# A change to a kernel

A Trainium2 kernel in raw Bass for eight cores. Each change is traced through the code before it is run; then its result is given, and at the end why.

## The inputs

From the reference program:

~~~python
kernel_name = 'mk_prb_d1_jaxref_2048_1448e3'
def setup_inputs(seed: int = 0):
    np.random.seed(seed)
    _w = jnp.asarray
    def _L0_attn_setup():
        import jax, jax.numpy as jnp
        import numpy as np
        B, T, D, S = (8, 4096, 2048, 64)
        key = jax.random.key(seed)
        ks = jax.random.split(key, 7)
        sd_in = 1.0 / np.sqrt(D)
        sd_s = 1.0 / np.sqrt(S)
        x = jax.random.normal(ks[0], (B, T, D), jnp.float32)
        Wa = jax.random.uniform(ks[1], (S, D), jnp.float32, -sd_in, sd_in)
        ba = jax.random.uniform(ks[2], (S,), jnp.float32, -sd_in, sd_in)
        Wb = jax.random.uniform(ks[3], (S, D), jnp.float32, -sd_in, sd_in)
        bb = jax.random.uniform(ks[4], (S,), jnp.float32, -sd_in, sd_in)
        Wout = jax.random.uniform(ks[5], (D, S), jnp.float32, -sd_s, sd_s)
        bout = jax.random.uniform(ks[6], (D,), jnp.float32, -sd_s, sd_s)
        return {'x': x, 'Wa': Wa, 'ba': ba, 'Wb': Wb, 'bb': bb, 'Wout': Wout, 'bout': bout}
    _L0_attn_in = _L0_attn_setup()
    def _L0_ffn_setup():
        import jax, jax.numpy as jnp
        import numpy as np
        B, S, D_IN, D_OUT = (4, 2048, 2048, 2048)
        EPS = 1e-10
        key = jax.random.key(seed)
        kx, kw, kb = jax.random.split(key, 3)
        x = jax.random.normal(kx, (B, S, D_IN), dtype=jnp.float32)
        weight = jax.random.normal(kw, (D_OUT, D_IN), dtype=jnp.float32) * 0.02
        bias = jax.random.normal(kb, (D_OUT,), dtype=jnp.float32) * 0.02
        return {'x': x, 'weight': weight, 'bias': bias}
    _L0_ffn_in = _L0_ffn_setup()
    _d = {
        "L0_attn_x": _L0_attn_in["x"],
        "L0_attn_Wa": _L0_attn_in["Wa"],
        "L0_attn_ba": _L0_attn_in["ba"],
        "L0_attn_Wb": _L0_attn_in["Wb"],
        "L0_attn_bb": _L0_attn_in["bb"],
        "L0_attn_Wout": _L0_attn_in["Wout"],
        "L0_attn_bout": _L0_attn_in["bout"],
        "L0_ffn_weight": _L0_ffn_in["weight"],
        "L0_ffn_bias": _L0_ffn_in["bias"],
    }
    _x0 = _d["L0_attn_x"]
    _d["L0_attn_x"] = jax.random.normal(jax.random.fold_in(jax.random.key(seed), 1), (8, 4096, 2048), dtype=_x0.dtype)
    del _x0
    return _d
~~~

## The kernel

This version passes the check below.

~~~python
import numpy as np
from contextlib import ExitStack
import concourse.bass as bass
import concourse.mybir as mybir
from concourse.bass_utils import run_bass_kernel_spmd
F32 = mybir.dt.float32
BF16 = mybir.dt.bfloat16
F16 = mybir.dt.float16
I32 = mybir.dt.int32
I16 = mybir.dt.int16
AF = mybir.ActivationFunctionType
OP = mybir.AluOpType
AX = mybir.AxisListType
T, D, S = 4096, 2048, 64
TT = 128
NT = T // TT
NCH = D // 128
NQ = 4
QW = D // NQ
NBANK = 6
NP = NT // 2
HD = D // 2
HC = NCH // 2
NSX = 6
MAGIC = 0x5F3759DF
INV_WN = 1.0 / (D * D)
EPS_W = 1e-10
EPS_LN = 1e-5
ABS_ACT = [c for c in range(NCH - 1) if c % 2 == 0]
ABS_DVE = [c for c in range(NCH - 1) if c % 2 == 1]
N_AA = len(ABS_ACT) + 2
N_AD = len(ABS_DVE) + 2
RND_DVE = [0, 4, 8, 12, 15]
RND_ACT = [c for c in range(NCH) if c not in RND_DVE]
PLAIN = ([(1, 2)] + [(0, q) for q in range(NQ)] + [(1, 0), (1, 1), (1, 3)]
         + [(2, q) for q in range(NQ)] + [(3, 2), (3, 3), (3, 0), (3, 1)])
NPL = len(PLAIN)
NFIRST = 7
PBANK = [6] + [i % NBANK for i in range(NPL - 1)]
SLOTS = [("X", "A11", "B11", None, 0, 0), ("Z", "A12", "B21", "ha0", 0, 0),
         ("X", "S2", "T2", None, 1, 0), ("Y", "S3", "T3", None, 1, 1),
         ("X", "S1", "T1", "hb1", 1, 1), ("Y", "A22", "T4", "hb0", 1, 0),
         ("X", "S4", "B22", "hd", 0, 1)]
NSL = 2 * len(SLOTS)
def unit_no(p, k):
    return NPL + NSL * (p - 2) + k + 1
def last_use(t):
    if t < 4:
        return 1 + max(i for i, (tt, _) in enumerate(PLAIN) if tt == t)
    return unit_no(t // 2, 3 if t % 2 == 0 else 11)
ORD = list(range(6)) + [t for n in range(3, NP) for t in (2 * n + 1, 2 * n)]
POS = {t: i for i, t in enumerate(ORD)}
TURNED = 6
def build():
    nc = bass.Bass("TRN2", target_bir_lowering=False)
    x_d = nc.dram_tensor("x", [T, D], F32, kind="ExternalInput").ap()
    wt_d = nc.dram_tensor("wt", [D, D], F32, kind="ExternalInput").ap()
    wab_d = nc.dram_tensor("wab", [128, NCH * 128], F32, kind="ExternalInput").ap()
    bab_d = nc.dram_tensor("bab", [128, 1], F32, kind="ExternalInput").ap()
    wo_d = nc.dram_tensor("wo", [S, D], F32, kind="ExternalInput").ap()
    bo_d = nc.dram_tensor("bo", [1, D], F32, kind="ExternalInput").ap()
    bi_d = nc.dram_tensor("bi", [1, D], F32, kind="ExternalInput").ap()
    idn_d = nc.dram_tensor("idn", [128, 128], F16, kind="ExternalInput").ap()
    y_d = nc.dram_tensor("y", [T, D], F32, kind="ExternalOutput").ap()
    with ExitStack() as est:
        e = est.enter_context
        def sb(name, shape, dt):
            return e(nc.sbuf_tensor(name, shape, dt))
        def sem(name):
            return e(nc.semaphore(name))
        wbuf = sb("wbuf", [128, NCH * D], F32)
        wab = sb("wab_s", [128, NCH * 128], BF16)
        wocv = sb("wocv", [65, D], BF16)
        sx = sb("sx", [128, NSX * D], F32)
        xnT = sb("xnT", [128, 4 * D], F16)
        hA = sb("hA", [65, 4 * TT], BF16)
        hD = sb("hD", [128, 2 * TT], BF16)
        sa = sb("sa", [64, 2 * TT], F32)
        sb0 = sb("sb0", [64, 2 * TT], F32)
        hs = sb("hs", [64, 2 * TT], F32)
        h_in = sb("h_in", [64, 1], F32)
        bab = sb("bab_s", [128, 1], F32)
        sidn = sb("sidn", [128, 128], F16)
        ones = sb("ones", [128, 128], F32)
        acc = sb("acc", [128, N_AA + N_AD], F32)
        tot = sb("tot", [128, 1], F32)
        scl = sb("scl", [128, 1], F32)
        inv = sb("inv", [128, 1], F32)
        ninv = sb("ninv", [128, 1], F32)
        bst = sb("bst", [128, 2 * 24], F32)
        mv = sb("mv", [128, 4 * 2], F32)
        msq = sb("msq", [128, 2], F32)
        uu = sb("uu", [128, 2], F32)
        yr = sb("yr", [128, 4], F32)
        p1r = sb("p1r", [128, 4], F32)
        nmr = sb("nmr", [128, 4], F32)
        magic = sb("magic", [128, 2], I32)
        two_i = sb("two_i", [128, 2], I32)
        shi = sb("shi", [128, 2], I32)
        pu = e(nc.psum_tensor("pu", [128, NBANK * QW], F32))
        pt = e(nc.psum_tensor("pt", [128, QW], F32))
        pab = e(nc.psum_tensor("pab", [128, 512], F32))
        s_x = [sem(f"s_x{i}") for i in range(NSX)]
        s_st = [sem(f"s_st{i}") for i in range(NSX)]
        s_w = [sem(f"s_w{c}") for c in range(NCH)]
        s_wl = sem("s_wl")
        s_idn = sem("s_idn")
        s_bab = sem("s_bab")
        s_bo = sem("s_bo")
        s_bi = sem("s_bi")
        s_wabl = sem("s_wabl")
        s_wol = sem("s_wol")
        s_wo2 = sem("s_wo2")
        s_brow = sem("s_brow")
        s_ms = sem("s_ms")
        s_aa = sem("s_aa")
        s_ad = sem("s_ad")
        s_sum = sem("s_sum")
        s_inv = sem("s_inv")
        s_hrow = sem("s_hrow")
        s_rnd = sem("s_rnd")
        s_rnv = sem("s_rnv")
        s_tern = sem("s_tern")
        s_T = sem("s_T")
        s_S = sem("s_S")
        s_mv = sem("s_mv")
        s_stats = sem("s_stats")
        s_xnb = sem("s_xnb")
        s_tr = sem("s_tr")
        s_xnT = sem("s_xnT")
        s_dt = sem("s_dt")
        s_ab = sem("s_ab")
        s_tanh = sem("s_tanh")
        s_scan = sem("s_scan")
        s_hsb = sem("s_hsb")
        s_unit = sem("s_unit")
        s_ev = sem("s_ev")
        s_v = sem("s_v")
        block = e(nc.Block())
        ptr = pt[:, :].bitcast(F16)
        def wslot(c):
            return wbuf[:, c * D:(c + 1) * D]
        wh = wbuf[:, :].bitcast(F16)
        def wpart(c, lo, hi):
            return wh[:, 2 * D * c + lo:2 * D * c + hi]
        def wpair(c, lo, hi):
            return wh[:, 2 * D * c:2 * D * (c + 2)].rearrange(
                "p (c w) -> p c w", c=2)[:, :, lo:hi]
        wint = xnT[:, 3 * D:4 * D].bitcast(I16)
        wo2 = wpart(5, HD, D).bitcast(BF16)
        xnb = wpair(6, HD, D)
        def xs(t, lo=0, hi=D):
            return sx[:, (t % NSX) * D + lo:(t % NSX) * D + hi]
        def xT(t, lo=0, hi=D):
            return xnT[:, (t % 4) * D + lo:(t % 4) * D + hi]
        def bank(b):
            if b == NBANK:
                return pt[:, :]
            return pu[:, b * QW:(b + 1) * QW]
        def sfac(n, i):
            c = {1: 0, 2: 1, 3: 2, 4: 3 + n % 2}[i]
            return wpart(c, HD, D)
        def left(p, name, c):
            if name == "A11":
                return xT(2 * p, 128 * c, 128 * (c + 1))
            if name == "A12":
                return xT(2 * p, HD + 128 * c, HD + 128 * (c + 1))
            if name == "A22":
                return xT(2 * p + 1, HD + 128 * c, HD + 128 * (c + 1))
            return sfac(p, int(name[1]))[:, 128 * c:128 * (c + 1)]
        def right(name, c, h):
            slot, lo = {"B11": (0, 0), "B21": (HC, 0), "B22": (HC, HD),
                        "T1": (0, D), "T2": (0, D + HD),
                        "T3": (HC, D), "T4": (HC, D + HD)}[name]
            return wpart(slot + c, lo + h * QW, lo + (h + 1) * QW)
        def slot_bank(p, k):
            x0, z0 = (0, 4) if p % 2 == 0 else (4, 0)
            return {"X": x0, "Y": 2, "Z": z0}[SLOTS[k // 2][0]] + k % 2
        def target(p, k):
            _, _, _, _, tile, half = SLOTS[k // 2]
            return 2 * p + tile, half * HD + (k % 2) * QW
        @block.sync
        def _(sync):
            def load(t):
                if t >= NSX:
                    sync.wait_ge(s_st[t % NSX], 32 * (t // NSX))
                sync.dma_start(out=xs(t), in_=x_d[TT * t:TT * (t + 1), :]
                               ).then_inc(s_x[t % NSX], 16)
            def store(t, lo, hi, evicted, inc=16):
                sync.wait_ge(s_ev, evicted)
                sync.dma_start(out=y_d[TT * t:TT * (t + 1), lo:hi], in_=xs(t, lo, hi)
                               ).then_inc(s_st[t % NSX], 16)
            def turn(t):
                sync.wait_ge(s_xnb, POS[t] + 1)
                sync.wait_ge(s_unit, last_use(t - 4))
                for half in range(2):
                    sync.dma_start_transpose(
                        out=xT(t, half * HD, (half + 1) * HD).rearrange(
                            "p (c w) -> p c w", c=HC),
                        in_=xnb[:, half, :]).then_inc(s_dt, 16)
            load(0)
            load(1)
            for c in range(NCH - 1):
                sync.dma_start(out=wslot(c),
                               in_=wt_d[128 * c:128 * (c + 1), :]
                               ).then_inc(s_w[c], 16)
            c = NCH - 1
            sync.dma_start(out=wbuf[:, c * D:c * D + HD],
                           in_=wt_d[128 * c:128 * (c + 1), 0:HD]).then_inc(s_w[c], 16)
            sync.dma_start(out=wbuf[:, c * D + HD:(c + 1) * D],
                           in_=wt_d[128 * c:128 * (c + 1), HD:D]).then_inc(s_wl, 16)
            load(2)
            load(3)
            sync.wait_ge(s_brow, 1)
            load(4)
            load(5)
            for t in range(4):
                store(t, 0, HD, last_use(t))
                store(t, HD, D, last_use(t))
                if t == 1:
                    load(7)
                    load(6)
            turn(7)
            for p in range(2, NP):
                n, m = p + 1, p + 2
                a, b = 2 * p, 2 * p + 1
                if m < NP:
                    load(2 * m + 1)
                if n < NP:
                    turn(2 * n)
                if m < NP:
                    load(2 * m)
                store(a, 0, HD, unit_no(p, 3))
                store(b, HD, D, unit_no(p, 9))
                if m < NP:
                    turn(2 * m + 1)
                store(b, 0, HD, unit_no(p, 11))
                if p + 1 < NP:
                    store(a, HD, D, unit_no(p, 13))
                else:
                    store(a, HD, HD + QW, unit_no(p, 12))
                    store(a, HD + QW, D, unit_no(p, 13))
            for i in range(NSX):
                tiles = len(range(i, NT, NSX))
                more = 16 if i == (NT - 2) % NSX else 0
                sync.wait_ge(s_st[i], 32 * tiles + more)
        @block.scalar
        def _(scalar):
            scalar.dma_start(out=sidn[:, :], in_=idn_d[:, :]).then_inc(s_idn, 16)
            scalar.dma_start(out=bab[:, :], in_=bab_d[:, :]).then_inc(s_bab, 16)
            scalar.dma_start(out=xs(4)[64:65, :], in_=bo_d[:, :]).then_inc(s_bo, 16)
            scalar.dma_start(out=xs(5)[64:65, :], in_=bi_d[:, :]).then_inc(s_bi, 16)
            def norm(t):
                scalar.wait_ge(s_stats, POS[t] + 1 if t >= TURNED or t in (2, 3) else
                               t // 2 * 2 + 2)
                if t == 3:
                    scalar.wait_ge(s_tern, NCH + 1)
                elif 4 <= t < TURNED:
                    scalar.wait_ge(s_unit, last_use(t - 4))
                i = t % 4
                if t < TURNED:
                    scalar.activation(xT(t), xs(t), AF.Identity, bias=nmr[:, i:i + 1],
                                      scale=yr[:, i:i + 1]).then_inc(s_xnb, 1)
                    return
                if POS[t] == TURNED:
                    scalar.wait_ge(s_T, 8)
                    scalar.wait_ge(s_unit, 14)
                else:
                    scalar.wait_ge(s_dt, 32 * (POS[t] - TURNED))
                two = xs(t).rearrange("p (h w) -> p h w", h=2)
                scalar.activation(xnb, two, AF.Identity, bias=nmr[:, i:i + 1],
                                  scale=yr[:, i:i + 1]).then_inc(s_xnb, 1)
            def resid(t):
                scalar.wait_ge(s_xnb, POS[t] + 1)
                i = t % 4
                scalar.activation(xs(t), xs(t), AF.Identity, bias=nmr[:, i:i + 1],
                                  scale=p1r[:, i:i + 1]).then_inc(s_v, 1)
            def evict_T(t, half):
                scalar.wait_ge(s_tr, 2 * POS[t] + half + 1)
                scalar.copy(xT(t, half * HD, (half + 1) * HD), ptr
                            ).then_inc(s_xnT, 1)
            def gates(n):
                scalar.wait_ge(s_ab, n + 1)
                if n >= 1:
                    scalar.wait_ge(s_scan, n)
                scalar.activation(sa[:, :], pab[0:64, 0:2 * TT], AF.Tanh,
                                  bias=bab[0:64, :])
                scalar.activation(sb0[:, :], pab[64:128, 0:2 * TT], AF.Tanh,
                                  bias=bab[64:128, :]).then_inc(s_tanh, 1)
            def states(n):
                scalar.wait_ge(s_scan, n + 1)
                if n >= 2:
                    scalar.wait_ge(s_unit, 8 * (n - 1) if n < 4 else
                                   unit_no(n - 2, NSL - 1))
                i = n % 2
                if n >= 2:
                    scalar.activation(hD[0:64, i * TT:(i + 1) * TT], hs[:, 0:TT],
                                      AF.Identity, bias=0.0, scale=inv[0:64, :])
                    scalar.activation(hD[64:128, i * TT:(i + 1) * TT], hs[:, TT:2 * TT],
                                      AF.Identity, bias=0.0, scale=ninv[0:64, :])
                scalar.activation(hA[0:64, 2 * i * TT:2 * (i + 1) * TT], hs[:, :],
                                  AF.Identity, bias=0.0, scale=inv[0:64, :]
                                  ).then_inc(s_hsb, 1)
            def absum(c, i, lo, hi):
                scalar.wait_ge(s_w[c], 16)
                if hi > HD and lo > 0:
                    scalar.wait_ge(s_wl, 16)
                if i >= 1:
                    scalar.wait_ge(s_aa, i)
                scalar.activation(pu[:, 0:hi - lo],
                                  wbuf[:, c * D + lo:c * D + hi], AF.Abs,
                                  accum_out=acc[:, i:i + 1]).then_inc(s_aa, 1)
            absum(0, 0, 0, D)
            norm(0)
            norm(1)
            absum(2, 1, 0, D)
            evict_T(0, 0)
            evict_T(0, 1)
            evict_T(1, 0)
            evict_T(1, 1)
            for i, c in enumerate(ABS_ACT):
                if i >= 2:
                    absum(c, i, 0, D)
                if i == 3:
                    resid(0)
                    resid(1)
            absum(NCH - 1, N_AA - 2, 0, QW)
            absum(NCH - 1, N_AA - 1, HD, HD + QW)
            scalar.wait_ge(s_inv, 1)
            scalar.wait_ge(s_bab, 16)
            for i, c in enumerate(RND_ACT):
                scalar.activation(wslot(c).bitcast(I16)[:, 0:D], wslot(c), AF.Identity,
                                  bias=0.0, scale=inv[:, :]).then_inc(s_rnd, 1)
                if i == 7:
                    gates(0)
            states(0)
            for n in range(1, NP):
                a, b = 2 * n, 2 * n + 1
                if n < TURNED // 2:
                    norm(a)
                    evict_T(a, 0)
                    norm(b)
                    evict_T(a, 1)
                    resid(a)
                    evict_T(b, 0)
                    evict_T(b, 1)
                    if n == 2:
                        norm(7)
                    resid(b)
                else:
                    norm(a)
                    resid(a)
                gates(n)
                states(n)
                if 4 <= n + 1 < NP:
                    norm(b + 2)
                if 3 <= n + 1 < NP:
                    resid(b + 2)
        @block.vector
        def _(vector):
            vector.memset(ones[:, :], 1.0)
            vector.memset(h_in[:, :], 0.0).then_inc(s_ms, 1)
            def stats(t):
                vector.wait_ge(s_x[t % NSX], 16 * (t // NSX + 1))
                lo = (t % 2) * 24
                for q in range(4):
                    vector.bn_stats(bst[:, lo + 6 * q:lo + 6 * q + 6],
                                    xs(t, 512 * q, 512 * (q + 1)))
                vector.drain()
                i = 2 * (t % 4)
                vector.bn_aggr(mv[:, i:i + 2], bst[:, lo:lo + 24]).then_inc(s_mv, 1)
            def scan(n):
                vector.wait_ge(s_tanh, n + 1)
                if n >= 1:
                    vector.wait_ge(s_hsb, n)
                vector.tensor_tensor_scan(hs[:, :], sa[:, :], sb0[:, :], h_in[:, 0:1],
                                          OP.mult, OP.add).then_inc(s_scan, 1)
                vector.drain()
                vector.tensor_copy(h_in[:, 0:1], hs[:, 2 * TT - 1:2 * TT])
            def add_to(out, b):
                vector.scalar_tensor_tensor(out, bank(b), scl[:, :], out,
                                            OP.mult, OP.add).then_inc(s_ev, 1)
            def plain(u):
                t, q = PLAIN[u]
                vector.wait_ge(s_v, POS[t] + 1)
                vector.wait_ge(s_unit, u + 1)
                add_to(xs(t, q * QW, (q + 1) * QW), PBANK[u])
            def take(p, k):
                t, lo = target(p, k)
                vector.wait_ge(s_v, POS[t] + 1)
                before = [j for j in range(k) if target(p, j) == (t, lo)]
                if before:
                    vector.wait_ge(s_ev, unit_no(p, before[-1]))
                vector.wait_ge(s_unit, unit_no(p, k))
                add_to(xs(t, lo, lo + QW), slot_bank(p, k))
            def absum(c, i, lo, hi):
                vector.wait_ge(s_w[c], 16)
                if hi > HD and lo > QW:
                    vector.wait_ge(s_wl, 16)
                vector.tensor_reduce(acc[:, N_AA + i:N_AA + i + 1],
                                     wbuf[:, c * D + lo:c * D + hi], axis=AX.X,
                                     op=OP.add, apply_absolute_value=True
                                     ).then_inc(s_ad, 1)
            def ternary(c):
                of = wint if c in RND_DVE else wslot(c).bitcast(I16)[:, 0:D]
                if c in RND_DVE:
                    vector.wait_ge(s_rnv, RND_DVE.index(c) + 2)
                else:
                    vector.wait_ge(s_rnd, RND_ACT.index(c) + 1)
                vector.tensor_scalar(wpart(c, 0, D), of, -1.0, 1.0,
                                     OP.max, OP.min).then_inc(s_tern, 1)
            def rounded(c):
                vector.wait_ge(s_tern, RND_DVE[RND_DVE.index(c) - 1] + 2)
                vector.tensor_scalar(wint, wslot(c), inv[:, :], None,
                                     OP.mult).then_inc(s_rnv, 1)
            def t1(c):
                vector.tensor_tensor(wpair(c, D, D + HD), wpair(c, HD, D),
                                     wpair(c, 0, HD), OP.subtract).then_inc(s_T, 1)
            def t3(c):
                vector.tensor_tensor(wpair(HC + c, D, D + HD), wpair(HC + c, HD, D),
                                     wpair(c, HD, D), OP.subtract).then_inc(s_T, 1)
            def t2(c):
                vector.tensor_tensor(wpair(c, D + HD, 2 * D), wpair(HC + c, D, D + HD),
                                     wpair(c, 0, HD), OP.add).then_inc(s_T, 1)
            def t4(c):
                vector.tensor_tensor(wpair(HC + c, D + HD, 2 * D), wpair(HC + c, 0, HD),
                                     wpair(c, D + HD, 2 * D), OP.subtract
                                     ).then_inc(s_T, 1)
            def s13(n):
                a, b = 2 * n, 2 * n + 1
                if n < TURNED // 2:
                    vector.wait_ge(s_xnT, 4 * n + 4)
                else:
                    vector.wait_ge(s_dt, 32 * (2 * n + 2 - TURNED))
                vector.tensor_tensor(sfac(n, 1), xT(b, 0, HD), xT(b, HD, D), OP.add
                                     ).then_inc(s_S, 1)
                vector.tensor_tensor(sfac(n, 3), xT(a, 0, HD), xT(b, 0, HD), OP.subtract
                                     ).then_inc(s_S, 1)
            def s2(n):
                vector.wait_ge(s_S, 4 * (n - 2) + 2)
                vector.tensor_tensor(sfac(n, 2), sfac(n, 1), xT(2 * n, 0, HD),
                                     OP.subtract).then_inc(s_S, 1)
            def s4(n):
                vector.wait_ge(s_S, 4 * (n - 2) + 3)
                vector.tensor_tensor(sfac(n, 4), xT(2 * n, HD, D), sfac(n, 2),
                                     OP.subtract).then_inc(s_S, 1)
            stats(0)
            stats(1)
            vector.wait_ge(s_bo, 16)
            vector.wait_ge(s_bi, 16)
            vector.tensor_tensor(wocv[64:65, :], xs(4)[64:65, :], xs(5)[64:65, :],
                                 OP.add).then_inc(s_brow, 1)
            for i, c in enumerate(ABS_DVE):
                absum(c, i, 0, D)
            absum(NCH - 1, N_AD - 2, QW, HD)
            absum(NCH - 1, N_AD - 1, HD + QW, D)
            vector.wait_ge(s_sum, 1)
            vector.reduce_sum(tot[:, :], pab[:, 256:256 + N_AA + N_AD], axis=AX.X)
            vector.drain()
            vector.tensor_scalar(scl[:, :], tot[:, :], INV_WN, EPS_W, OP.mult, OP.add)
            vector.drain()
            vector.reciprocal(inv[:, :], scl[:, :]).then_inc(s_inv, 1)
            vector.drain()
            for i, lo in enumerate((0, HD)):
                vector.tensor_scalar(wint[:, lo:lo + HD], wslot(0)[:, lo:lo + HD],
                                     inv[:, :], None, OP.mult).then_inc(s_rnv, 1)
                vector.wait_ge(s_rnv, i + 1)
                vector.tensor_scalar(wpart(0, lo, lo + HD), wint[:, lo:lo + HD],
                                     -1.0, 1.0, OP.max, OP.min).then_inc(s_tern, 1)
            for c in range(NCH):
                if c > 0:
                    ternary(c)
                if c == 5:
                    stats(2)
                elif c == 8:
                    stats(3)
                elif c == 13:
                    scan(0)
                elif c == 9:
                    vector.tensor_scalar(ninv[:, :], inv[:, :], -1.0, None, OP.mult
                                         ).then_inc(s_inv, 1)
                if c + 2 in RND_DVE:
                    rounded(c + 2)
            stats(4)
            stats(5)
            for u in range(NFIRST):
                plain(u)
            plain(7)
            for c in range(0, HC, 2):
                t1(c)
            scan(1)
            t3(0)
            t3(2)
            plain(8)
            plain(9)
            stats(ORD[6])
            t3(4)
            t3(6)
            plain(10)
            stats(ORD[7])
            plain(11)
            vector.wait_ge(s_T, 8)
            t2(0)
            t2(2)
            plain(12)
            plain(13)
            t2(4)
            t2(6)
            plain(14)
            s13(2)
            s2(2)
            s4(2)
            plain(15)
            scan(2)
            for p in range(2, NP):
                n, m = p + 1, p + 2
                take(p, 0)
                take(p, 1)
                if p == 2:
                    vector.wait_ge(s_T, 12)
                    t4(0)
                    t4(2)
                take(p, 2)
                take(p, 3)
                if p == 2:
                    t4(4)
                    t4(6)
                take(p, 4)
                take(p, 5)
                if m < NP:
                    stats(2 * m + 1)
                take(p, 6)
                take(p, 7)
                if m < NP:
                    stats(2 * m)
                take(p, 8)
                if n < NP:
                    scan(n)
                take(p, 9)
                if n < NP:
                    s13(n)
                take(p, 10)
                if n < NP:
                    s2(n)
                take(p, 11)
                if n < NP:
                    s4(n)
                take(p, 12)
                take(p, 13)
        @block.tensor
        def _(tensor):
            used = {}
            def turn(t, half):
                if half == 0:
                    tensor.wait_ge(s_xnb, POS[t] + 1)
                if POS[t] > 0 or half > 0:
                    tensor.wait_ge(s_xnT, 2 * POS[t] + half)
                if t == 2 and half == 0:
                    tensor.wait_ge(s_ev, 1)
                for c in range(8):
                    lo = half * HD + 128 * c
                    ins = tensor.transpose(ptr[:, 128 * c:128 * (c + 1)],
                                           xT(t, lo, lo + 128), sidn[:, :])
                ins.then_inc(s_tr, 1)
            def gate(n):
                if n < TURNED // 2:
                    tensor.wait_ge(s_xnT, 4 * n + 4)
                else:
                    tensor.wait_ge(s_dt, 32 * (2 * n + 2 - TURNED))
                if n >= 1:
                    tensor.wait_ge(s_tanh, n)
                two = xnT[:, (2 * n % 4) * D:(2 * n % 4 + 2) * D].rearrange(
                    "p (t w) -> p t w", t=2)
                for c in range(NCH):
                    ins = tensor.matmul(pab[:, 0:2 * TT], wab[:, 128 * c:128 * (c + 1)],
                                        two[:, :, 128 * c:128 * (c + 1)],
                                        start=(c == 0), stop=(c == NCH - 1))
                ins.then_inc(s_ab, 1)
            def plain_part(u, lo, hi):
                t, q = PLAIN[u]
                b = PBANK[u]
                if lo == 0:
                    if b in used:
                        tensor.wait_ge(s_ev, used[b])
                    used[b] = u + 1
                for c in range(lo, hi):
                    tensor.matmul(bank(b), xT(t, 128 * c, 128 * (c + 1)),
                                  wpart(c, q * QW, (q + 1) * QW), start=(c == 0),
                                  stop=False)
            def plain_mix(u):
                t, q = PLAIN[u]
                tensor.wait_ge(s_hsb, t // 2 + 1)
                tensor.matmul(bank(PBANK[u]), hA[:, (t % 4) * TT:(t % 4 + 1) * TT],
                              wocv[:, q * QW:(q + 1) * QW], start=False, stop=True
                              ).then_inc(s_unit, 1)
            def plain(u):
                plain_part(u, 0, NCH)
                plain_mix(u)
            def slot(p, k):
                _, lname, rname, state, _, _ = SLOTS[k // 2]
                b = slot_bank(p, k)
                h = k % 2
                tensor.wait_ge(s_ev, used[b])
                used[b] = unit_no(p, k)
                if p == 2 and rname[0] == "T":
                    tensor.wait_ge(s_T, {"1": 4, "3": 8, "2": 12, "4": 16}[rname[1]])
                if lname[0] == "S":
                    tensor.wait_ge(s_S, 4 * (p - 2) + {"1": 1, "3": 2, "2": 3, "4": 4
                                                       }[lname[1]])
                fresh = lname in ("A11", "A12", "S3")
                for c in range(HC):
                    ins = tensor.matmul(bank(b), left(p, lname, c), right(rname, c, h),
                                        start=(fresh and c == 0),
                                        stop=(state is None and c == HC - 1),
                                        skip_group_check=not fresh)
                i = p % 2
                if state is not None:
                    tensor.wait_ge(s_hsb, p + 1)
                if state == "ha0":
                    ins = tensor.matmul(bank(b), hA[:, 2 * i * TT:(2 * i + 1) * TT],
                                        wocv[:, h * QW:(h + 1) * QW],
                                        start=False, stop=True,
                                        skip_group_check=not fresh)
                elif state == "hb0":
                    ins = tensor.matmul(bank(b), hA[:, (2 * i + 1) * TT:2 * (i + 1) * TT],
                                        wocv[:, h * QW:(h + 1) * QW],
                                        start=False, stop=True,
                                        skip_group_check=not fresh)
                elif state == "hb1":
                    ins = tensor.matmul(bank(b), hA[:, (2 * i + 1) * TT:2 * (i + 1) * TT],
                                        wocv[:, HD + h * QW:HD + (h + 1) * QW],
                                        start=False, stop=True,
                                        skip_group_check=not fresh)
                elif state == "hd":
                    if p == 2:
                        tensor.wait_ge(s_wo2, 32)
                    ins = tensor.matmul(bank(b), hD[:, i * TT:(i + 1) * TT],
                                        wo2[:, h * QW:(h + 1) * QW],
                                        start=False, stop=True,
                                        skip_group_check=not fresh)
                ins.then_inc(s_unit, 1)
            tensor.wait_ge(s_idn, 16)
            turn(0, 0)
            turn(0, 1)
            turn(1, 0)
            turn(1, 1)
            def busy(n):
                for _ in range(n):
                    tensor.matmul(bank(5), xnT[:, 0:128], xnT[:, 0:QW], start=True,
                                  stop=True)
            tensor.wait_ge(s_ms, 1)
            tensor.wait_ge(s_xnT, 4)
            tensor.wait_ge(s_w[NCH - 2], 16)
            busy(5)
            tensor.wait_ge(s_w[NCH - 1], 16)
            busy(4)
            tensor.wait_ge(s_wl, 16)
            busy(2)
            tensor.wait_ge(s_aa, N_AA)
            tensor.wait_ge(s_ad, N_AD)
            tensor.matmul(pab[:, 256:256 + N_AA + N_AD], ones[:, :], acc[:, :],
                          start=True, stop=True).then_inc(s_sum, 1)
            busy(6)
            for c in range(NCH):
                if c == 0:
                    tensor.wait_ge(s_tern, 1)
                    for u in (1, 2, 5, 6):
                        plain_part(u, 0, 1)
                    tensor.wait_ge(s_tern, 2)
                    for u in (3, 4, 0):
                        plain_part(u, 0, 1)
                else:
                    tensor.wait_ge(s_tern, c + 2)
                    for u in range(NFIRST):
                        plain_part(u, c, c + 1)
                if c == 6:
                    tensor.wait_ge(s_wabl, 16)
                    gate(0)
            tensor.wait_ge(s_brow, 1)
            tensor.wait_ge(s_hrow, 1)
            tensor.wait_ge(s_wol, 16)
            for u in range(NFIRST):
                plain_mix(u)
            turn(2, 0)
            plain_part(7, 0, HC)
            turn(2, 1)
            plain_part(7, HC, NCH)
            plain_mix(7)
            turn(3, 0)
            plain_part(8, 0, HC)
            turn(3, 1)
            plain_part(8, HC, NCH)
            gate(1)
            plain_part(9, 0, NCH)
            plain_mix(8)
            plain_mix(9)
            plain(10)
            turn(4, 0)
            plain(11)
            turn(4, 1)
            plain(12)
            turn(5, 0)
            plain(13)
            turn(5, 1)
            plain(14)
            gate(2)
            plain(15)
            for p in range(2, NP):
                n = p + 1
                for k in range(NSL):
                    slot(p, k)
                    if n < NP and k == 6:
                        gate(n)
        @block.gpsimd
        def _(g):
            g.memset(magic[:, :], MAGIC)
            g.memset(two_i[:, :], 2)
            def chain(first, last):
                k = last - first + 1
                i = first % 4
                both = mv[:, 2 * i:2 * (i + k)].rearrange("p (t s) -> p s t", s=2)
                r = yr[:, i:i + k]
                u, m, h = uu[:, 0:k], msq[:, 0:k], shi[:, 0:k]
                g.wait_ge(s_mv, POS[last] + 1)
                if last >= 4:
                    g.wait_ge(s_xnb, POS[last - 4] + 1)
                    g.wait_ge(s_v, POS[last - 4] + 1)
                g.drain()
                g.tensor_scalar(u, both[:, 1, :], EPS_LN, None, OP.add)
                g.drain()
                g.tensor_tensor(h, u.bitcast(I32), two_i[:, 0:k], OP.divide)
                g.tensor_scalar(u, u, -0.5, None, OP.mult)
                g.drain()
                g.tensor_tensor(r.bitcast(I32), magic[:, 0:k], h, OP.subtract)
                for _i in range(3):
                    for c in range(k):
                        g.drain()
                        g.tensor_scalar(m[:, c:c + 1], r[:, c:c + 1], r[:, c:c + 1], u[:, c:c + 1],
                                        OP.mult, OP.mult)
                        g.drain()
                        g.tensor_scalar(r[:, c:c + 1], m[:, c:c + 1], 1.5, r[:, c:c + 1], OP.add, OP.mult)
                g.drain()
                g.tensor_tensor(nmr[:, i:i + k], both[:, 0, :], r, OP.mult)
                g.tensor_scalar(p1r[:, i:i + k], r, 1.0, None, OP.add)
                g.drain()
                g.tensor_scalar(nmr[:, i:i + k], nmr[:, i:i + k], -1.0, None, OP.mult)
                g.drain().then_inc(s_stats, k)
            chain(0, 1)
            g.wait_ge(s_wl, 16)
            g.dma_start(out=wab[:, :], in_=wab_d[:, :]).then_inc(s_wabl, 16)
            g.dma_start(out=wocv[0:64, :], in_=wo_d[:, :]).then_inc(s_wol, 16)
            g.wait_ge(s_inv, 1)
            for i in range(4):
                g.tensor_scalar(hA[64:65, i * TT:(i + 1) * TT], ones[64:65, :],
                                inv[64:65, :], None, OP.mult)
            g.drain().then_inc(s_hrow, 1)
            chain(2, 2)
            chain(3, 3)
            chain(4, 5)
            for t in ORD[TURNED:TURNED + 2]:
                chain(t, t)
            g.wait_ge(s_unit, 14)
            g.wait_ge(s_T, 8)
            g.dma_start(out=wo2[0:64, :], in_=wo_d[:, HD:D]).then_inc(s_wo2, 16)
            g.dma_start(out=wo2[64:128, :], in_=wo_d[:, HD:D]).then_inc(s_wo2, 16)
            for t in ORD[TURNED + 2:]:
                chain(t, t)
    return nc
_CACHE = {}
def kernel(L0_attn_x, L0_attn_Wa, L0_attn_ba, L0_attn_Wb, L0_attn_bb,
           L0_attn_Wout, L0_attn_bout, L0_ffn_weight, L0_ffn_bias):
    f32 = np.float32
    x = np.ascontiguousarray(np.asarray(L0_attn_x, dtype=f32))
    wab = np.concatenate([np.asarray(L0_attn_Wa, dtype=f32),
                          np.asarray(L0_attn_Wb, dtype=f32)], axis=0)
    wab = np.ascontiguousarray(wab.reshape(128, NCH, 128).transpose(2, 1, 0)
                               ).reshape(128, NCH * 128)
    bab = np.concatenate([np.asarray(L0_attn_ba, dtype=f32),
                          np.asarray(L0_attn_bb, dtype=f32)]).reshape(128, 1)
    wo = np.ascontiguousarray(np.asarray(L0_attn_Wout, dtype=f32).T)
    bo = np.asarray(L0_attn_bout, dtype=f32).reshape(1, D)
    wt = np.ascontiguousarray(np.asarray(L0_ffn_weight, dtype=f32).T)
    bi = np.asarray(L0_ffn_bias, dtype=f32).reshape(1, D)
    if "nc" not in _CACHE:
        _CACHE["nc"] = build()
    nc = _CACHE["nc"]
    idn = np.eye(128, dtype=f32).astype(np.float16)
    shared = dict(wab=wab, bab=bab, wo=wo, bo=bo, bi=bi, wt=wt, idn=idn)
    in_maps = [dict(shared, x=np.ascontiguousarray(x[b])) for b in range(8)]
    res = run_bass_kernel_spmd(nc, in_maps, core_ids=list(range(8)))
    out = np.stack([np.asarray(res.results[b]["y"]) for b in range(8)], axis=0)
    return out.astype(np.float32, copy=False)
~~~

## The check

Each version is built for the chip and then run in the instruction-level simulator with its race detector on. The run must end, and the outputs must be finite and agree with the reference within bounds. A version can fail by a data race, a semaphore race, a deadlock, NaN or inf, wrong values, a read of memory that it has not written, or a refusal by the build. The simulator fills memory that was never written with NaN and refuses most reads of bytes that still belong to an earlier tile.

## Change 1, to the kernel above

~~~diff
--- before.py
+++ after.py
@@ -48,9 +48,11 @@
     if t < 4:
         return 1 + max(i for i, (tt, _) in enumerate(PLAIN) if tt == t)
     return unit_no(t // 2, 3 if t % 2 == 0 else 11)
-ORD = list(range(6)) + [t for n in range(3, NP) for t in (2 * n + 1, 2 * n)]
+ORD = list(range(8)) + [t for n in range(4, NP) for t in (2 * n + 1, 2 * n)]
 POS = {t: i for i, t in enumerate(ORD)}
 TURNED = 6
+def normed(t, half):
+    return POS[t] + 1 if t < TURNED else TURNED + 2 * (POS[t] - TURNED) + half + 1
 def build():
     nc = bass.Bass("TRN2", target_bir_lowering=False)
     x_d = nc.dram_tensor("x", [T, D], F32, kind="ExternalInput").ap()
@@ -128,7 +130,7 @@
         s_xnb = sem("s_xnb")
         s_tr = sem("s_tr")
         s_xnT = sem("s_xnT")
-        s_dt = sem("s_dt")
+        s_dt = [sem(f"s_dt{h}") for h in range(2)]
         s_ab = sem("s_ab")
         s_tanh = sem("s_tanh")
         s_scan = sem("s_scan")
@@ -191,13 +193,13 @@
                 sync.dma_start(out=y_d[TT * t:TT * (t + 1), lo:hi], in_=xs(t, lo, hi)
                                ).then_inc(s_st[t % NSX], 16)
             def turn(t):
-                sync.wait_ge(s_xnb, POS[t] + 1)
                 sync.wait_ge(s_unit, last_use(t - 4))
                 for half in range(2):
+                    sync.wait_ge(s_xnb, normed(t, half))
                     sync.dma_start_transpose(
                         out=xT(t, half * HD, (half + 1) * HD).rearrange(
                             "p (c w) -> p c w", c=HC),
-                        in_=xnb[:, half, :]).then_inc(s_dt, 16)
+                        in_=xnb[:, half, :]).then_inc(s_dt[half], 16)
             load(0)
             load(1)
             for c in range(NCH - 1):
@@ -218,23 +220,24 @@
                 store(t, 0, HD, last_use(t))
                 store(t, HD, D, last_use(t))
                 if t == 1:
+                    load(6)
                     load(7)
-                    load(6)
+                if t == 2:
+                    turn(6)
             turn(7)
             for p in range(2, NP):
-                n, m = p + 1, p + 2
+                m = p + 2
                 a, b = 2 * p, 2 * p + 1
                 if m < NP:
                     load(2 * m + 1)
-                if n < NP:
-                    turn(2 * n)
-                if m < NP:
                     load(2 * m)
                 store(a, 0, HD, unit_no(p, 3))
                 store(b, HD, D, unit_no(p, 9))
                 if m < NP:
                     turn(2 * m + 1)
                 store(b, 0, HD, unit_no(p, 11))
+                if m < NP:
+                    turn(2 * m)
                 if p + 1 < NP:
                     store(a, HD, D, unit_no(p, 13))
                 else:
@@ -265,13 +268,14 @@
                 if POS[t] == TURNED:
                     scalar.wait_ge(s_T, 8)
                     scalar.wait_ge(s_unit, 14)
-                else:
-                    scalar.wait_ge(s_dt, 32 * (POS[t] - TURNED))
-                two = xs(t).rearrange("p (h w) -> p h w", h=2)
-                scalar.activation(xnb, two, AF.Identity, bias=nmr[:, i:i + 1],
-                                  scale=yr[:, i:i + 1]).then_inc(s_xnb, 1)
+                for half in range(2):
+                    if POS[t] > TURNED:
+                        scalar.wait_ge(s_dt[half], 16 * (POS[t] - TURNED))
+                    scalar.activation(xnb[:, half, :], xs(t, half * HD, (half + 1) * HD),
+                                      AF.Identity, bias=nmr[:, i:i + 1],
+                                      scale=yr[:, i:i + 1]).then_inc(s_xnb, 1)
             def resid(t):
-                scalar.wait_ge(s_xnb, POS[t] + 1)
+                scalar.wait_ge(s_xnb, normed(t, 1))
                 i = t % 4
                 scalar.activation(xs(t), xs(t), AF.Identity, bias=nmr[:, i:i + 1],
                                   scale=p1r[:, i:i + 1]).then_inc(s_v, 1)
@@ -345,16 +349,20 @@
                     evict_T(b, 0)
                     evict_T(b, 1)
                     if n == 2:
-                        norm(7)
+                        norm(6)
                     resid(b)
-                else:
+                elif n > 3:
                     norm(a)
                     resid(a)
                 gates(n)
+                if n == 2:
+                    norm(7)
                 states(n)
-                if 4 <= n + 1 < NP:
+                if n == 2:
+                    resid(6)
+                    resid(7)
+                elif 3 <= n < NP - 1:
                     norm(b + 2)
-                if 3 <= n + 1 < NP:
                     resid(b + 2)
         @block.vector
         def _(vector):
@@ -431,7 +439,8 @@
                 if n < TURNED // 2:
                     vector.wait_ge(s_xnT, 4 * n + 4)
                 else:
-                    vector.wait_ge(s_dt, 32 * (2 * n + 2 - TURNED))
+                    for half in range(2):
+                        vector.wait_ge(s_dt[half], 16 * (2 * n + 2 - TURNED))
                 vector.tensor_tensor(sfac(n, 1), xT(b, 0, HD), xT(b, HD, D), OP.add
                                      ).then_inc(s_S, 1)
                 vector.tensor_tensor(sfac(n, 3), xT(a, 0, HD), xT(b, 0, HD), OP.subtract
@@ -566,7 +575,8 @@
                 if n < TURNED // 2:
                     tensor.wait_ge(s_xnT, 4 * n + 4)
                 else:
-                    tensor.wait_ge(s_dt, 32 * (2 * n + 2 - TURNED))
+                    for half in range(2):
+                        tensor.wait_ge(s_dt[half], 16 * (2 * n + 2 - TURNED))
                 if n >= 1:
                     tensor.wait_ge(s_tanh, n)
                 two = xnT[:, (2 * n % 4) * D:(2 * n % 4 + 2) * D].rearrange(
@@ -723,27 +733,30 @@
                 u, m, h = uu[:, 0:k], msq[:, 0:k], shi[:, 0:k]
                 g.wait_ge(s_mv, POS[last] + 1)
                 if last >= 4:
-                    g.wait_ge(s_xnb, POS[last - 4] + 1)
+                    g.wait_ge(s_xnb, normed(last - 4, 1))
                     g.wait_ge(s_v, POS[last - 4] + 1)
                 g.drain()
                 g.tensor_scalar(u, both[:, 1, :], EPS_LN, None, OP.add)
                 g.drain()
                 g.tensor_tensor(h, u.bitcast(I32), two_i[:, 0:k], OP.divide)
-                g.tensor_scalar(u, u, -0.5, None, OP.mult)
                 g.drain()
                 g.tensor_tensor(r.bitcast(I32), magic[:, 0:k], h, OP.subtract)
+                g.tensor_scalar(u, u, -0.5, None, OP.mult)
+                cols = [slice(c, c + 1) for c in range(k)]
                 for _i in range(3):
-                    for c in range(k):
-                        g.drain()
-                        g.tensor_scalar(m[:, c:c + 1], r[:, c:c + 1], r[:, c:c + 1], u[:, c:c + 1],
+                    g.drain()
+                    for c in cols:
+                        g.tensor_scalar(m[:, c], r[:, c], r[:, c], u[:, c],
                                         OP.mult, OP.mult)
-                        g.drain()
-                        g.tensor_scalar(r[:, c:c + 1], m[:, c:c + 1], 1.5, r[:, c:c + 1], OP.add, OP.mult)
+                    g.drain()
+                    for c in cols:
+                        g.tensor_scalar(r[:, c], m[:, c], 1.5, r[:, c],
+                                        OP.add, OP.mult)
                 g.drain()
-                g.tensor_tensor(nmr[:, i:i + k], both[:, 0, :], r, OP.mult)
+                for c in cols:
+                    g.tensor_scalar(nmr[:, i + c.start:i + c.stop], both[:, 0, c], -1.0,
+                                    r[:, c], OP.mult, OP.mult)
                 g.tensor_scalar(p1r[:, i:i + k], r, 1.0, None, OP.add)
-                g.drain()
-                g.tensor_scalar(nmr[:, i:i + k], nmr[:, i:i + k], -1.0, None, OP.mult)
                 g.drain().then_inc(s_stats, k)
             chain(0, 1)
             g.wait_ge(s_wl, 16)
~~~

### Trace

**Step 1. The hunks in order.**
- `ORD` becomes 0..7, then 9, 8, 11, 10, and so on. `normed(t, half)` gives `s_xnb` targets.
- `s_dt` becomes two semaphores, one per half.
- `turn` waits per half on `s_xnb`.
- Sync order: `load(6)`, `load(7)`; `turn(6)` after the stores of tile 2; `load(2m)` moves up; `turn(2m)` moves into iteration p.
- `norm` writes `xnb` by halves; `resid` waits for `normed(t, 1)`.
- The scalar loop moves tile 6 into n=2, beside tile 7.
- `s13` and `gate` wait for both `s_dt`.
- `chain` reorders the Newton steps on `uu`, `msq`, `yr`, `nmr`, with fewer drains.

**Step 2. Does every engine follow the new `ORD`?** Vector runs `stats(ORD[6])`, `stats(ORD[7])`, so 6 then 7, then `stats(2 * m + 1)`, `stats(2 * m)` from m=4: 9, 8, 11, 10. GpSimd chains over `ORD`. Scalar at n=2 does `norm(6)`, `norm(7)`, `resid(6)`, `resid(7)`. At n=3 `elif n > 3` is false, then 9. At n=4 come 8, then 11. At n=14, tile 31; at n=15, tile 30. The orders of `s_mv`, `s_stats`, `s_xnb` and `s_v` agree, each from one engine.

**Step 3. Are the `s_xnb` numbers right?** Six whole-tile increments come first. Tile 6 takes it to 7 and 8, tile 7 to 9 and 10, tile 9 to 11 and 12. `normed(6, 0)` = 7, `normed(7, 1)` = 6+2+2 = 10, `normed(9, 1)` = 6+4+2 = 12. For t < 6 it is the old `POS[t] + 1`. The values match.

**Step 4. Can an `s_dt` wait be met by the wrong DMA?** The Trainium skill warns that two DMAs in flight on one semaphore can fill each other's count. `turn(7)` half 0 starts only after `s_xnb` 9, made by an activation behind `wait_ge(s_dt[0], 16)`. So each semaphore has one transpose in flight, and 16 means landed. `norm(9)` waits for 32 on each: two turns. `gate(3)` waits for 16*(8-6) = 32; `gate(4)` for 64, tiles 6, 7, 9, 8; `gate(15)` for 16*26, tiles 6..31. All transposes issue from SP, one stream, so the two-stream corruption does not arise.

**Step 5. May half of `xnb` be overwritten while the other is read?** `xnb[:, 0, :]` lies in weight slot 6 and `xnb[:, 1, :]` in slot 7; they are disjoint. Each half is rewritten after its own `s_dt`. The first use keeps `s_T` 8 and `s_unit` 14: T1 and T3 have then read those columns, and units 15 and 16 are (3, 0) and (3, 1), q below 2. No reader remains.

**Step 6. Does `turn(6)` overwrite live data?** It writes `xT` slot 2. `last_use(2)` = 12, and units 11 and 12 follow `gate(1)` on TensorE, whose matmuls complete in program order. `turn(7)` needs unit 16, past every reader of tile 3.

**Step 7. `turn(2m)` now runs in iteration p; who still reads tile 2p?** `last_use(2p)` is only `unit_no(p, 3)`, and `s4(p)` on Vector also reads `xT(2 * n, HD, D)`, while S4 is waited for only at k=12. Is that read ordered? Before the turn, sync passes `store(b, 0, HD, unit_no(p, 11))`, so `take(p, 11)` has finished. `s4(p)` was issued in iteration p-1 (or before p=2), and between them `stats(2 * m + 1)` in p runs `vector.drain()`; it exists exactly when m < NP, as the turn does. The read is closed by that drain. `turn(2m+1)` waits for `unit_no(p, 11)`, behind S1 and S3, so `s13(p)` has read tile 2p+1.

**Step 8. Deadlock around the start.** `norm(6)` needs chain 6, hence `stats(6)`, hence `load(6)`, issued after `store(1)` at `s_ev` 8; Vector has done plain(7) before `stats(6)`. Unit 14 is plain(13), before `turn(5, 1)` on TensorE, and its bank 0 needs only `s_ev` 8. `turn(6)` stands behind `s_ev` 12, which Vector gives at plain(11) without needing tile 6 normalised. `norm(7)` stands after `gates(2)` and needs `turn(6)`; `states(2)` follows and needs `scan(2)`, after plain(15), which needs only `gate(2)` and `s_tanh` 2. `turn(7)` needs `s_ev` 16, plain(15). No arrow points back.

**Step 9. Deadlock in the steady loop.** In p=2: `load(9)` and `load(8)` wait for the issued stores of tiles 3 and 2. `stats(9)` after take 5 feeds chain 9. Scalar at n=3 needs `gate(3)`, after k=6, then `scan(3)` after take 8, then does `norm(9)`. `turn(9)` waits for `unit_no(2, 11)`. Scalar at n=4 opens with `norm(8)`, waiting for that turn and `stats(8)`, after take 7. `turn(8)` follows, then the last store of tile 4. None of these waits on that store. In p=13, m=15 turns 31 and 30; p=14 turns nothing. `load(2m)` in p waits for tile 2p-2, whose final store closed iteration p-1.

**Step 10. Statistics buffers.** `stats(6)` writes `mv` slot 2 after plain(7), which followed `turn(2, 0)`, hence `norm(2)`, hence chain 2. `stats(7)` follows plain(8), which followed `turn(3, 0)`. `stats(9)` writes slot 1 after `take(2, 4)`, which waits for `s_v` 6, and `stats(11)` after `take(3, 4)` at `s_v` 8. For `bst`, `scan(2)` drains between `stats(7)` and `stats(9)`. `yr` and `p1r` are guarded by `normed(last - 4, 1)` and `s_v`: for chain 10, `s_xnb` 8 and `s_v` 7.

**Step 11. `chain` with fewer drains.** `h` reads `u`, then a drain, then `u` is rewritten: the write after read is ordered. A drain opens each Newton round before `m` reads `r` and `u`, and another stands before `r` reads `m`. With k=2 the columns are independent. After the last drain, `nmr` takes `both[:, 0, c]`, -1.0 and `r[:, c]`, giving -mean*r; `c.start` is 0 or 1, so the index is right. The operand form, an immediate with a [128, 1] pointer, is that of the 1.5 step. The final drain precedes `s_stats`.

**Step 12. Residuals.** `resid(6)` rewrites `xs(6)` in place after `s_xnb` 8, both halves read. `take(3, ·)` waits for `s_v` 7 and 8. One extra semaphore stays below the 256 on the core, of which some are reserved.

**Step 13. Weighing.** No fault was found. The riskiest new access is `turn(2m)` over tile 2p while `s4(p)` might be reading; the drain in `stats(2 * m + 1)` together with the `s_ev` wait for `unit_no(p, 11)` closes it. The version is expected to pass.

Verdict before the run: it passes the check (chance of passing: 88 in 100).

### Result

The version passed the check. It also gave the right result on a Trainium2 chip.

## Why change 1 passed

A near version deadlocked:

~~~text
DeadlockException: Deadlock detected!
simulate(): machine quiescent with 5 timeline(s) still parked — deadlock:
  Core 0: ACT waits for an instruction of its own.
  Core 0: ACT is stuck at I-490 (EventSemaphore, just before kernel.py:278): s_xnb (Sem150) is 7 and must be >= 8. ACT I-495 (Activation, kernel.py:273) would add 1, but comes 5 instructions after this wait, on the same engine; 24 more instructions would add to it.
  Core 0: DVE is stuck at I-976 (EventSemaphore, just before kernel.py:369): s_x3 (Sem103) is 16 and must be >= 32. SP I-99 (DMACopy, kernel.py:187) would add 16, but comes 5 instructions after I-94, where SP is stuck; 3 more instructions would add to it.
[cut]
~~~

From that version to this one (the hunks that bear on the fault; 9 others are left out):

~~~diff
--- before.py
+++ after.py
@@ -350,12 +352,16 @@
                         norm(6)
                     resid(b)
-                else:
+                elif n > 3:
                     norm(a)
                     resid(a)
                 gates(n)
+                if n == 2:
+                    norm(7)
                 states(n)
-                if 4 <= n + 1 < NP:
+                if n == 2:
+                    resid(6)
+                    resid(7)
+                elif 3 <= n < NP - 1:
                     norm(b + 2)
-                if 3 <= n + 1 < NP:
                     resid(b + 2)
         @block.vector
~~~

The easiest place to break was ACT's own order of `norm` and `resid`. `resid(t)` waits on `s_xnb`, which only ACT's `norm` raises, so each `norm` must stand earlier on that queue. At n=2 the new code issues `norm(6)`, then `norm(7)` after `gates(2)`, and only then `resid(6)` and `resid(7)`, whose targets are 8 and 10.

In the near version `if 4 <= n + 1 < NP` skips `norm(b + 2)` at n=2, while `if 3 <= n + 1 < NP` still issues `resid(7)`. Six tiles plus tile 6 give `s_xnb` 7; `resid(7)` needs 8, which matches I-490. The next increment, I-495, is likely a second `norm(6)` from the plain `else` at n=3: its three waits fit the distance of five. That version never issues `norm(7)`: the increments still to come are 13 `norm(a)` and 12 `norm(b + 2)`, the 25 the message counts.

SP is then likely parked in `turn(7)`, ahead of `load(9)`. That load is the missing increment on `s_x3`, so `stats(9)` holds DVE. `elif n > 3` and the added `norm(7)` prevent all this. The rule, that an engine parked at a wait cannot reach its own later increment, comes from the message.

The trace in hindsight. The forecast was right. Step 2 decided it by listing ACT's order at n=2, and step 8 by placing `norm(7)` after `gates(2)` with inputs that wait for nothing behind it.

One phrase in step 8 is false: plain(15) "needs only `gate(2)` and `s_tanh` 2". It also waits for `s_ev` 10 (bank 2), `s_hsb` 2, `s_v` 4 and `s_unit` 16, and stands behind `s13(2)`, `s2(2)` and `s4(2)`. All of these come without `norm(7)`, so the conclusion stands.

The other counts hold when redone: 7, 10 and 12 for `normed`, 416 for `gate(15)`, 12 and 16 for `last_use`. The pass agrees with step 7's ordering of `s4(p)` before `turn(2m)`, and the chip run gave the right result too.

To carry over. When a change moves a prologue iteration's work in a software-pipelined loop, list for one engine every wait on a semaphore that the same engine raises. Check that each needed increment is issued exactly once and before its wait, in the peeled trips above all.
